# A change to a kernel

A Trainium2 kernel in raw Bass. Each change is traced through the code before it is run; then its result is given, and at the end why.

## The inputs

From the reference program:

~~~python
kernel_name = 'mk_dlrm_tower_d1_rec_r8_6eff44'
~~~

The reference program's inputs, by name, type and shape:

~~~text
r_dense_output: float32 [2048, 128]
ids: int32 [2048, 26]
tbl_0: float32 [1000, 128]
tbl_1: float32 [1000, 128]
tbl_2: float32 [12500, 128]
tbl_3: float32 [1000, 128]
tbl_4: float32 [1000, 128]
tbl_5: float32 [1250, 128]
tbl_6: float32 [1000, 128]
tbl_7: float32 [125000, 128]
tbl_8: float32 [12500, 128]
tbl_9: float32 [1000, 128]
tbl_10: float32 [1000, 128]
tbl_11: float32 [12500, 128]
tbl_12: float32 [12500, 128]
tbl_13: float32 [1000, 128]
tbl_14: float32 [1250, 128]
tbl_15: float32 [1000, 128]
tbl_16: float32 [1000, 128]
tbl_17: float32 [12500, 128]
tbl_18: float32 [1250, 128]
tbl_19: float32 [1000, 128]
tbl_20: float32 [1250, 128]
tbl_21: float32 [1000, 128]
tbl_22: float32 [1250, 128]
tbl_23: float32 [1000, 128]
tbl_24: float32 [1000, 128]
tbl_25: float32 [1250, 128]
W_top1: float32 [607, 512]
b_top1: float32 [512]
W_top2: float32 [512, 256]
b_top2: float32 [256]
W_top3: float32 [256, 1]
~~~

## The kernel

This version passes the check below. Lines that stand in the diff are not repeated here, as marked.

~~~python
import concourse.bass as bass
from concourse import mybir
from contextlib import ExitStack
P = 128
QUAD = 32
B, D = 2048, 128
SPARSE = 26
F = SPARSE + 1
PAIRS = F * (F - 1) // 2
G = F - 1
N1, N2 = 512, 256
TILES = 2
CHUNK = TILES * P
CHUNKS = B // CHUNK
BANK = 512
LOOKUPS = [1, 2, 4, 5, 7, 10, 20]
VOCAB, VK = 1000, 8
VP = VOCAB // VK
U = len(LOOKUPS)
PARTS = 2
ONEHOTS = 3
# ... lines 22 to 27 stand in the diff
assert sorted(XSLOTS + LOOKUPS) == list(range(F)) and XSLOTS[0] == 0
FEATURES = [("lookup", 0), ("lookup", 1)]
for n in range(max(NT, U - 2)):
    FEATURES += [(0, n)] * (n < NT) + [("lookup", n + 2)] * (n + 2 < U)
# ... lines 32 to 38 stand in the diff
PG_SAMPLES = BANKS * MB * SQ
PGROUPS = P // PG_SAMPLES
DVE_QUADRANTS, ACT_QUADRANTS = (0, 1, 2), (3,)
MIXED = [("transpose", 0), ("transpose", 1)]
for n in range(max(NT - 2, PGROUPS)):
    MIXED += [("products", n)] * (n < PGROUPS) + [("transpose", n + 2)] * (n + 2 < NT)
KP = -(-PAIRS // P)
NB1, NB2 = N1 // P, N2 // P
def k_rows(i):
    return min(P, PAIRS - i * P)
def packs():
    row = 0
    for p in range(F - 1):
        g = p + 1
        while g < F:
            n = min(F - g, P - row % P)
# ... lines 55 to 61 stand in the diff
def former_use(order, i, c):
    same = [n for n in range(len(order)) if order[n] == order[i]]
    before = [n for n in same if n < i]
    return (before[-1], c) if before else (same[-1], c - 1)
def dlrm_tower(nc, dense, ids, tables, w_top1, b_top1, w_top2, b_top2, w_top3, out):
    fp32 = mybir.dt.float32
    fp32r = mybir.dt.float32r
    fp16 = mybir.dt.float16
    i32 = mybir.dt.int32
    ALU = mybir.AluOpType
    ACT = mybir.ActivationFunctionType
    with ExitStack() as ctx:
        def sbuf(name, shape, dt=fp32):
            return ctx.enter_context(nc.sbuf_tensor(name, shape, dt))
        def psum(name, shape):
            return ctx.enter_context(nc.psum_tensor(name, shape, fp32))
# ... lines 78 to 103 stand in the diff
        tbl = sbuf("tbl", [VP, U, PARTS, VK, D], fp32r)
        rows32 = sbuf("rows32", [VP, VK], i32)
        rows = sbuf("rows", [VP, VK], fp16)
        onehot = [sbuf(f"onehot{i}", [VP, VK, CHUNK], fp32r) for i in range(ONEHOTS)]
        Fps = psum("Fps", [P, MLP_BANK + 2, BANK])
# ... lines 109 to 123 stand in the diff
        consts = sem("consts")
        ident16_ready = sem("ident16_ready")
        rows_ready = sem("rows_ready")
        lidx16_ready = sem("lidx16_ready")
        spread = sem("spread")
        spread_out = sem("spread_out")
        onehot_ready = sem("onehot_ready")
        looked_up = sem("looked_up")
# ... lines 132 to 143 stand in the diff
        l2_done = sem("l2_done")
        h2_ready = sem("h2_ready")
        l3_done = sem("l3_done")
        y_ready = sem("y_ready")
        y_stored = sem("y_stored")
        def t_count(c, h, t):
            return (c * TILES + h) * NT + t + 1
        def p_count(c, h, k):
            return (c * TILES + h) * PGROUPS + k + 1
        def products_of_quadrant(c, h, k, q):
            b0 = h * P + k * PG_SAMPLES
            dst = I[0:G, :, b0:b0 + PG_SAMPLES].rearrange("p g (a m s) -> p a m s g", a=BANKS, m=MB)
            src = Gps[QUAD * q:QUAD * q + G, k % 2, :, 0:MB * SQ * G].rearrange(
                "p a (m s g) -> p a m s g", m=MB, s=SQ)
            return dst[:, :, :, q, :], src[:, :, :, q, :]
        def pack_piece(eng, piece, first, n_samples):
            p, g, n, row = piece
            at = row % P
            samples = slice(first, first + n_samples)
            return eng.dma_start(XP[at:at + n, row // P, samples], I[p:p + 1, g - 1:g - 1 + n, samples])
# ... lines 164 to 221 stand in the diff
                pack_last(h)
        @block.gpsimd
        def _(pool):
            pool.memset(ident[:, :], 0.0).then_inc(consts, 1)
            pool.iota(rows32[:, :], pattern=[[1, VK]], base=0, channel_multiplier=VK).then_inc(consts, 1)
            pool.wait_ge(consts, 2)
            pool.affine_select(out=ident[:, :], in_=ident[:, :], compare_op=ALU.not_equal, fill=1.0,
                               base=0, pattern=[[-1, P]], channel_multiplier=1).then_inc(consts, 1)
            def gather_tile(c, h):
                pool.wait_ge(idx_landed[h], (c + 1) * 16)
                pool.sem_inc(gathers_begun, 1)
                for t, slots in enumerate(TGROUPS):
                    for s in slots:
                        if s:
                            pool.indirect_dma_start(
                                X[h][:, XSLOTS.index(s), :], None, tables[s - 1][:, :],
                                bass.IndirectOffsetOnAxis(idx[h][:, s - 1:s], 0)).then_inc(x_landed[h][t], 16)
            gather_tile(0, 0)
            gather_tile(0, 1)
# ... lines 241 to 259 stand in the diff
                    act.wait_ge(xd_ready, c * TILES)
                act.wait_ge(looked_up, c * U + u + 1)
                src = Fps[:, FILL_BANK[FILL_ORDER.index(("lookup", u))], 0:CHUNK].rearrange("d (h b) -> d h b", h=TILES)
                act.activation(XT[:, :, :, LOOKUPS[u]], src, ACT.Copy).then_inc(lookups_out, 1)
            def transpose_out(c, h, t):
                act.wait_ge(transposed, t_count(c, h, t))
                slots = TGROUPS[t]
                act.activation(XT[:, h, :, step_slice(slots)],
                               Fps[:, FILL_BANK[FILL_ORDER.index((h, t))], 0:len(slots) * P].rearrange(
                                   "d (f b) -> d b f", f=len(slots)), ACT.Copy).then_inc(transposes_out, 1)
            def features_out(c, first=False):
                for kind, n in FEATURES:
                    if kind == "lookup":
                        lookup_out(c, n, first)
                    else:
                        transpose_out(c, 0, n)
            def pairs_out(c, h, k):
                if h == 0 and k == 0 and not (isinstance(c, int) and c == 0):
                    act.wait_ge(packed, 16 * len(PACKS) * c)
                act.wait_ge(products_done, p_count(c, h, k))
                for q in ACT_QUADRANTS:
                    dst, src = products_of_quadrant(c, h, k, q)
                    last = act.activation(dst, src, ACT.Copy)
                last.then_inc(pairs_act, 1)
            def tile1_and_pairs_out(c):
                for what, n in MIXED:
                    if what == "transpose":
# ... lines 287 to 353 stand in the diff
                index = lidx_all[0:VP, u:u + 1, :].to_broadcast([VP, VK, CHUNK])
                row = rows[:, :].unsqueeze(2).to_broadcast([VP, VK, CHUNK])
                dve.tensor_tensor(onehot[u % ONEHOTS][:, :, :], index, row, ALU.is_equal
                                  ).then_inc(onehot_ready, 1)
            def one_hots(c, first=False):
                for u in range(ONEHOTS, U):
                    one_hot(c, u, first)
            def dense_out(c, h, first=False):
# ... lines 362 to 368 stand in the diff
                dve.wait_ge(products_done, p_count(c, h, k))
                for q in DVE_QUADRANTS:
# ... lines 371 to 378 stand in the diff
                    one_hot(c, u)
# ... lines 380 to 386 stand in the diff
                dve.wait_ge(tbl_hi, u + 1)
                dve.tensor_tensor(tbl[:, u, 1, :, :], tbl32[u % STAGES], tbl[:, u, 0, :, :],
# ... lines 389 to 439 stand in the diff
                    pe.wait_ge(lookups_out, c0 * U + n + 1)
                else:
                    pe.wait_ge(transposes_out, t_count(c0, kind, n))
            def look_up(c, u, first):
                i = FILL_ORDER.index(("lookup", u))
                wait_for_bank(c, i)
                pe.wait_ge(onehot_ready, c * U + u + 1)
                if first:
                    pe.wait_ge(tbl_lo, u + 1)
                for k in range(VK):
                    for part in range(PARTS):
                        last = pe.matmul(Fps[:, FILL_BANK[i], 0:CHUNK], tbl[:, u, part, k, :], onehot[u % ONEHOTS][:, k, :],
                                         start=(k == 0 and part == 0), stop=(k == VK - 1 and part == PARTS - 1))
                last.then_inc(looked_up, 1)
            def transpose_group(c, h, t):
                i = FILL_ORDER.index((h, t))
                slots = TGROUPS[t]
                if t == 0:
                    pe.wait_ge(dense_landed[h], 16 * (c + 1))
                pe.wait_ge(x_landed[h][t], 16 * sum(s > 0 for s in slots) * (c + 1))
                wait_for_bank(c, i)
                for n, s in enumerate(slots):
                    last = pe.transpose(Fps[:, FILL_BANK[i], n * P:(n + 1) * P], X[h][:, XSLOTS.index(s), :], ident[:, :])
                last.then_inc(transposed, 1)
            def features(c, first=False):
                for kind, n in FEATURES:
                    if kind == "lookup":
                        look_up(c, n, first)
                    else:
                        transpose_group(c, 0, n)
            def products(c, h, k, first=False):
                if k == 0:
                    pe.wait_ge(lookups_out, (c + 1) * U)
                    pe.wait_ge(transposes_out, t_count(c, h, NT - 1))
                if not (first and k < 2):
                    pe.wait_ge(pairs_dve, p_count(c, h, k) - 2)
                    pe.wait_ge(pairs_act, p_count(c, h, k) - 2)
                for m in range(BANKS * MB):
                    b = k * PG_SAMPLES + m * SQ
                    at = (m % MB) * SQ * G
                    last = pe.matmul(Gps[:, k % 2, m // MB, at:at + SQ * G],
                                     XT[:, h, b:b + SQ, :], XT[:, h, b:b + SQ, 1:F], start=True, stop=True)
                last.then_inc(products_done, 1)
            def tile1_and_products(c, first=False):
                for what, n in MIXED:
                    if what == "transpose":
# ... lines 486 to 564 stand in the diff
    import numpy as _np
    import concourse.bacc as _bacc
    from concourse import mybir as _mybir
    from concourse.bass_utils import run_bass_kernel_spmd as _run
    nc = _bacc.Bacc("TRN2", target_bir_lowering=False, num_devices=1)
    arrays, args = {}, []
    for name in _INS:
        a = _np.ascontiguousarray(inputs[name])
        arrays[f"in_{name}_dram"] = a
        args.append(nc.dram_tensor(f"in_{name}_dram", a.shape, _mybir.dt.from_np(a.dtype), kind="ExternalInput").ap())
    out = nc.dram_tensor("out_0_dram", (B, 1), _mybir.dt.float32, kind="ExternalOutput").ap()
    dlrm_tower(nc, args[0], args[1], args[2:2 + SPARSE], *args[2 + SPARSE:], out)
    r = _run(nc, [arrays], core_ids=[0])
    return r.results[0]["out_0_dram"]
~~~

## The check

Each version is built for the chip and then run in the instruction-level simulator with its race detector on. The run must end, and the outputs must be finite and agree with the reference within bounds. A version can fail by a data race, a semaphore race, a deadlock, NaN or inf, wrong values, a read of memory that it has not written, or a refusal by the build. The simulator fills memory that was never written with NaN and refuses most reads of bytes that still belong to an earlier tile. The race detector takes semaphore waits and drains, with what follows from them, as order. Queue order serves between TensorE's matmuls and transposes, except in the row-tile case below; on another engine it does not order a compute instruction's write after an earlier compute instruction's read, whatever the distance. It also counts as data races, when nothing orders them, two engines on one PSUM bank and 32-partition quadrant, reads included; two matmuls from different row tiles of one tiling mode into one bank and quadrant; and two Pool instructions in which different Q7 cores both read or both write the same 16 partitions, the cores being counted from each operand's start partition. A wait on an engine's compute instruction covers its earlier compute instructions. Most reads of SBUF or PSUM bytes last written under another tensor's name are refused, padding included.

## Change 1, to the kernel above

~~~diff
--- before.py
+++ after.py
@@ -22,6 +22,15 @@
 SG = BANK // CHUNK
 SGROUPS = [list(range(u, min(U, u + SG))) for u in range(0, U, SG)]
 NS = len(SGROUPS)
+ID_RUNS = []
+for u in range(U):
+    if u and LOOKUPS[u] == LOOKUPS[u - 1] + 1:
+        ID_RUNS[-1][1] += 1
+    else:
+        ID_RUNS.append([u, 1])
+LATER_TILES = B // P - TILES
+TURNED = BANK // P
+TURNS = [range(t, min(LATER_TILES, t + TURNED)) for t in range(0, LATER_TILES, TURNED)]
 TGROUPS = [[0, 3, 6, 9], [8, 11, 14, 17], [12, 15, 18, 21], [13, 16, 19, 22], [23, 24, 25, 26]]
 NT = len(TGROUPS)
 XSLOTS = [s for slots in TGROUPS for s in slots]
@@ -32,7 +41,6 @@
 FILL_ORDER = FEATURES + [(1, t) for t in range(NT)]
 FILL_BANK = [i % 4 for i in range(len(FEATURES))] + [t % 2 for t in range(NT)]
 MLP_BANK = 2
-STEPS = [(c, 0, CHUNK) for c in range(CHUNKS - 1)] + [(CHUNKS - 1, h * P, P) for h in range(TILES)]
 SQ = P // QUAD
 MB = 4
 BANKS = 2
@@ -55,7 +63,10 @@
             yield p, g, n, row
             g, row = g + n, row + n
 PACKS = list(packs())
+PAIR_BLOCKS = [(slice(0, P), slice(0, KP - 1)), (slice(0, k_rows(KP - 1)), slice(KP - 1, KP))]
 POOL_PACKS = range(1, len(PACKS), 3)
+SP_LAST_PACKS = [n for n in range(len(PACKS)) if n not in POOL_PACKS]
+IDX_AFTER = 2 * len(PACKS) // 3
 def step_slice(slots):
     step = slots[1] - slots[0] if len(slots) > 1 else 1
     return slice(slots[0], slots[-1] + 1, step)
@@ -78,26 +89,33 @@
         def sem(name):
             return ctx.enter_context(nc.semaphore(name))
         idx = [sbuf(f"idx{h}", [P, SPARSE], i32) for h in range(TILES)]
-        lidx = sbuf("lidx", [P, TILES, SPARSE], i32)
         lidx16 = sbuf("lidx16", [P, TILES, SPARSE], fp16)
+        later_ids = sbuf("later_ids", [P, LATER_TILES, SPARSE], i32)
+        later_ids16 = sbuf("later_ids16", [P, LATER_TILES, U], fp16)
+        turned_ids = nc.dram_tensor("turned_ids", (U, B - CHUNK), fp16, kind="Internal").ap()
         lidx_all = sbuf("lidx_all", [P, U, CHUNK], fp16)
         X = [sbuf(f"X{h}", [P, len(XSLOTS), D]) for h in range(TILES)]
         XT = sbuf("XT", [D, TILES, P, QUAD])
-        XD = sbuf("XD", [D, CHUNK])
+        XD = sbuf("XD", [D, PARTS, CHUNK], fp32r)
         scratch = sbuf("scratch", [P, G * CHUNK])
         I = scratch[0:QUAD, :].rearrange("p (g b) -> p g b", g=G)
         STAGES = G * CHUNK // (VK * D)
         tbl32 = [scratch[0:VP, i * VK * D:(i + 1) * VK * D].rearrange("p (k d) -> p k d", k=VK)
                  for i in range(STAGES)]
         XP = sbuf("XP", [P, KP, CHUNK])
-        W1 = sbuf("W1", [P, KP, N1])
-        W1D = sbuf("W1D", [D, 2, N1])
+        XPR = sbuf("XPR", [P, PARTS, KP, CHUNK], fp32r)
+        W1 = sbuf("W1", [P, PARTS, KP, N1], fp32r)
+        W1D = sbuf("W1D", [D, PARTS, N1], fp32r)
         W2 = sbuf("W2", [P, NB1, N2])
         W3 = sbuf("W3", [P, NB2])
         b1 = sbuf("b1", [P, NB1])
         b2 = sbuf("b2", [P, NB2])
         h1 = sbuf("h1", [P, NB1, CHUNK])
         h2 = sbuf("h2", [P, NB2, CHUNK])
+        NH = N1 // TILES
+        w1_in = [XP[:, :, :], h1[:, 0:KP, :]]
+        w1d_in = [scratch[:, STAGES * VK * D:STAGES * VK * D + N1], h2[:, :, :].rearrange("p m b -> p (m b)")]
+        ids_on_rows = h1[0:U, :, :].rearrange("u k b -> u (k b)").bitcast(fp16)
         y = sbuf("y", [1, CHUNK])
         ident = sbuf("ident", [P, P])
         ident16 = sbuf("ident16", [P, P], fp16)
@@ -109,15 +127,23 @@
         Hps = Fps[:, MLP_BANK:MLP_BANK + 2, :]
         Gps = psum("Gps", [P, 2, BANKS, BANK])
         idx_landed = [sem(f"idx_landed{h}") for h in range(TILES)]
-        lidx_landed = sem("lidx_landed")
+        later_ids_landed = sem("later_ids_landed")
+        later_ids_ready = sem("later_ids_ready")
+        ids_turned = sem("ids_turned")
+        ids_turned_out = sem("ids_turned_out")
+        ids_in_dram = sem("ids_in_dram")
+        spread_landed = sem("spread_landed")
         dense_landed = [sem(f"dense_landed{h}") for h in range(TILES)]
         x_landed = [[sem(f"x_landed{h}_{t}") for t in range(NT)] for h in range(TILES)]
         gathers_begun = sem("gathers_begun")
         tbl_landed = [sem(f"tbl_landed{i}") for i in range(STAGES)]
         tbl_hi = sem("tbl_hi")
         tbl_lo = sem("tbl_lo")
-        w1_landed = sem("w1_landed")
+        w1_landed = [sem(f"w1_landed{i}") for i in range(2)]
         w1d_landed = sem("w1d_landed")
+        w1_hi = sem("w1_hi")
+        w1d_hi = sem("w1d_hi")
+        w1_lo = sem("w1_lo")
         w1d_summed = sem("w1d_summed")
         mlp_landed = sem("mlp_landed")
         pads_zeroed = sem("pads_zeroed")
@@ -132,12 +158,14 @@
         transposed = sem("transposed")
         lookups_out = sem("lookups_out")
         transposes_out = sem("transposes_out")
+        xd_hi = sem("xd_hi")
         xd_ready = sem("xd_ready")
+        xp_hi = sem("xp_hi")
+        xp_ready = sem("xp_ready")
         products_done = sem("products_done")
         pairs_dve = sem("pairs_dve")
         pairs_act = sem("pairs_act")
         packed = sem("packed")
-        packed_last = [sem(f"packed_last{h}") for h in range(TILES)]
         packed_by_pool = sem("packed_by_pool")
         l1_done = sem("l1_done")
         h1_ready = sem("h1_ready")
@@ -164,58 +192,66 @@
         block = ctx.enter_context(nc.Block())
         @block.sync
         def _(sp):
-            def load_tile(c, h, first=False):
-                part = bass.ds(c * CHUNK + h * P if first else sp.snap(c * CHUNK + h * P), P)
-                if not first:
-                    sp.wait_ge(transposed, t_count(c - 1, h, NT - 1))
+            def load_tile(c, h):
+                part = bass.ds(sp.snap(c * CHUNK + h * P), P)
+                sp.wait_ge(transposed, t_count(c - 1, h, NT - 1))
                 sp.dma_start(idx[h][:, :], ids[part, :]).then_inc(idx_landed[h], 16)
                 sp.dma_start(X[h][:, 0, :], dense[part, :]).then_inc(dense_landed[h], 16)
-            def load_lookup_indices(c, first=False):
-                part = bass.ds(c * CHUNK if first else sp.snap(c * CHUNK), CHUNK)
-                if not first:
-                    sp.wait_ge(lidx16_ready, c)
-                sp.dma_start(lidx[:, :, :], ids[part, :].rearrange("(t p) f -> p t f", p=P)
-                             ).then_inc(lidx_landed, 16)
-            def pack(c):
+            def spread_lookup_indices(c):
+                samples = bass.ds(sp.snap((c - 1) * CHUNK), CHUNK)
+                sp.wait_ge(onehot_ready, c * U)
+                sp.dma_start(lidx_all[0:VP, :, :], turned_ids[:, samples].partition_broadcast(VP)
+                             ).then_inc(spread_landed, 16)
+            def pack(c, between=None):
                 sp.wait_ge(pairs_dve, p_count(c, 1, PGROUPS - 1))
                 sp.wait_ge(pairs_act, p_count(c, 1, PGROUPS - 1))
-                for piece in PACKS:
+                for n, piece in enumerate(PACKS):
+                    if between and n == IDX_AFTER:
+                        between()
                     pack_piece(sp, piece, 0, CHUNK).then_inc(packed, 16)
             def pack_last(h):
-                if h == 0:
-                    sp.wait_ge(l1_done, (CHUNKS - 1) * NB1)
+                sp.wait_ge(xp_ready, CHUNKS - 1)
                 sp.wait_ge(pairs_dve, p_count(CHUNKS - 1, h, PGROUPS - 1))
                 sp.wait_ge(pairs_act, p_count(CHUNKS - 1, h, PGROUPS - 1))
-                for n, piece in enumerate(PACKS):
-                    if h == 0 or n not in POOL_PACKS:
-                        pack_piece(sp, piece, h * P, P).then_inc(packed_last[h], 16)
-            load_tile(0, 0, True)
-            load_lookup_indices(0, True)
+                for n in SP_LAST_PACKS:
+                    pack_piece(sp, PACKS[n], h * P, P).then_inc(packed, 16)
+            for h in range(TILES):
+                sp.dma_start(idx[h][:, :], ids[h * P:(h + 1) * P, :]).then_inc(idx_landed[h], 16)
+            sp.dma_start(X[0][:, 0, :], dense[0:P, :]).then_inc(dense_landed[0], 16)
             for u in range(U):
                 if u >= STAGES:
                     sp.wait_ge(tbl_lo, u - STAGES + 1)
                 sp.dma_start(tbl32[u % STAGES], tables[LOOKUPS[u] - 1].rearrange("(p k) d -> p k d", k=VK)
                              ).then_inc(tbl_landed[u % STAGES], 16)
                 if u == 1:
-                    load_tile(0, 1, True)
-                    load_lookup_indices(1)
-            sp.dma_start(W1[:, 0:KP - 1, :], w_top1[D:D + (KP - 1) * P, :].rearrange("(k p) n -> p k n", p=P)
-                         ).then_inc(w1_landed, 16)
-            sp.dma_start(W1[0:k_rows(KP - 1), KP - 1, :], w_top1[D + (KP - 1) * P:D + PAIRS, :]
-                         ).then_inc(w1_landed, 16)
+                    sp.dma_start(X[1][:, 0, :], dense[P:2 * P, :]).then_inc(dense_landed[1], 16)
+                    sp.dma_start(later_ids[:, :, :], ids[CHUNK:B, :].rearrange("(t p) f -> p t f", p=P)
+                                 ).then_inc(later_ids_landed, 16)
             for k in range(2):
-                sp.dma_start(W1D[:, k, :], w_top1[k * (D + PAIRS):k * (D + PAIRS) + D, :]).then_inc(w1d_landed, 16)
+                sp.dma_start(w1d_in[k], w_top1[k * (D + PAIRS):k * (D + PAIRS) + D, :]).then_inc(w1d_landed, 16)
+            def load_w1(half):
+                cols = slice(half * NH, (half + 1) * NH)
+                sp.dma_start(w1_in[half][:, 0:KP - 1, :],
+                             w_top1[D:D + (KP - 1) * P, cols].rearrange("(k p) n -> p k n", p=P)
+                             ).then_inc(w1_landed[half], 16)
+                sp.dma_start(w1_in[half][0:k_rows(KP - 1), KP - 1, :], w_top1[D + (KP - 1) * P:D + PAIRS, cols]
+                             ).then_inc(w1_landed[half], 16)
+            load_w1(0)
             sp.dma_start(W2[:, :, :], w_top2.rearrange("(k p) n -> p k n", p=P)).then_inc(mlp_landed, 16)
             with nc.allow_non_contiguous_dma(reason="1024 values in all, once"):
                 sp.dma_start(b1[:, :], b_top1.rearrange("(k p) -> p k", p=P)).then_inc(mlp_landed, 16)
                 sp.dma_start(b2[:, :], b_top2.rearrange("(k p) -> p k", p=P)).then_inc(mlp_landed, 16)
                 sp.dma_start(W3[:, :], w_top3.rearrange("(k p) o -> p (k o)", p=P)).then_inc(mlp_landed, 16)
+            sp.wait_ge(ids_turned_out, len(TURNS))
+            sp.dma_start(turned_ids, ids_on_rows[:, 0:B - CHUNK]).then_inc(ids_in_dram, 16)
             load_tile(1, 0)
+            sp.wait_ge(ids_in_dram, 16)
+            spread_lookup_indices(1)
+            load_w1(1)
             load_tile(1, 1)
             with sp.Fori(1, CHUNKS - 1) as c:
-                load_lookup_indices(c + 1)
-                pack(c - 1)
-                load_tile(c + 1, 0)
+                pack(c - 1, between=lambda: load_tile(c + 1, 0))
+                spread_lookup_indices(c + 1)
                 load_tile(c + 1, 1)
             pack(CHUNKS - 2)
             for h in range(TILES):
@@ -241,19 +277,26 @@
             with pool.Fori(1, CHUNKS) as c:
                 gather_tile(c, 0)
                 gather_tile(c, 1)
-            pool.wait_ge(pairs_dve, p_count(CHUNKS - 1, 1, PGROUPS - 1))
-            pool.wait_ge(pairs_act, p_count(CHUNKS - 1, 1, PGROUPS - 1))
-            for n in POOL_PACKS:
-                pack_piece(pool, PACKS[n], P, P).then_inc(packed_by_pool, 16)
+            for h in range(TILES):
+                pool.wait_ge(xp_ready, CHUNKS - 1)
+                pool.wait_ge(pairs_dve, p_count(CHUNKS - 1, h, PGROUPS - 1))
+                pool.wait_ge(pairs_act, p_count(CHUNKS - 1, h, PGROUPS - 1))
+                for n in POOL_PACKS:
+                    pack_piece(pool, PACKS[n], h * P, P).then_inc(packed_by_pool, 16)
         @block.scalar
         def _(act):
-            def spread_indices_out(c):
+            def indices_out():
                 for o, us in enumerate(SGROUPS):
-                    act.wait_ge(spread, c * NS + o + 1)
+                    act.wait_ge(spread, o + 1)
                     n = len(us)
                     act.activation(lidx_all[:, us[0]:us[0] + n, :],
                                    Hps[:, o % 2, 0:n * CHUNK].rearrange("p (u b) -> p u b", u=n),
                                    ACT.Copy).then_inc(spread_out, 1)
+            def later_indices_out():
+                for o, ts in enumerate(TURNS):
+                    act.wait_ge(ids_turned, o + 1)
+                    act.activation(ids_on_rows[:, ts[0] * P:(ts[-1] + 1) * P],
+                                   Hps[0:U, o % 2, 0:len(ts) * P], ACT.Copy).then_inc(ids_turned_out, 1)
             def lookup_out(c, u, first):
                 if u == 0 and not first:
                     act.wait_ge(products_done, p_count(c - 1, 1, PGROUPS - 1))
@@ -287,67 +330,74 @@
                         transpose_out(c, 1, n)
                     else:
                         pairs_out(c, 0, n)
-            def mlp_out(step, n_samples=CHUNK, first_row=None):
+            def layers_out(c):
                 for n in range(NB1):
-                    act.wait_ge(l1_done, step * NB1 + n + 1)
-                    act.activation(h1[:, n, 0:n_samples], Hps[:, n % 2, 0:n_samples], ACT.Relu,
-                                   bias=b1[:, n:n + 1]).then_inc(h1_ready, 1)
+                    act.wait_ge(l1_done, c * NB1 + n + 1)
+                    act.activation(h1[:, n, :], Hps[:, n % 2, 0:CHUNK], ACT.Relu, bias=b1[:, n:n + 1]
+                                   ).then_inc(h1_ready, 1)
                 for m in range(NB2):
-                    act.wait_ge(l2_done, step * NB2 + m + 1)
-                    act.activation(h2[:, m, 0:n_samples], Hps[:, m, 0:n_samples], ACT.Relu,
-                                   bias=b2[:, m:m + 1]).then_inc(h2_ready, 1)
-                if first_row is None:
-                    first_row = act.snap(step * CHUNK)
-                if not (isinstance(step, int) and step == 0):
-                    act.wait_ge(y_stored, step * 16)
-                act.wait_ge(l3_done, step + 1)
-                act.activation(y[:, 0:n_samples], Hps[0:1, 0, 0:n_samples], ACT.Copy).then_inc(y_ready, 1)
-                act.wait_ge(y_ready, step + 1)
-                act.dma_start(out[bass.ds(first_row, n_samples), :].rearrange("b o -> o b"),
-                              y[:, 0:n_samples]).then_inc(y_stored, 16)
+                    act.wait_ge(l2_done, c * NB2 + m + 1)
+                    act.activation(h2[:, m, :], Hps[:, m, 0:CHUNK], ACT.Relu, bias=b2[:, m:m + 1]
+                                   ).then_inc(h2_ready, 1)
+            def result_out(c):
+                fixed = isinstance(c, int)
+                first_row = c * CHUNK if fixed else act.snap(c * CHUNK)
+                if not (fixed and c == 0):
+                    act.wait_ge(y_stored, c * 16)
+                act.wait_ge(l3_done, c + 1)
+                act.activation(y[:, :], Hps[0:1, 0, 0:CHUNK], ACT.Copy).then_inc(y_ready, 1)
+                act.wait_ge(y_ready, c + 1)
+                act.dma_start(out[bass.ds(first_row, CHUNK), :].rearrange("b o -> o b"), y[:, :]
+                              ).then_inc(y_stored, 16)
+            def tile1_pairs_and_result_out(c):
+                pairs_out(c, 1, 0)
+                result_out(c - 1)
+                for k in range(1, PGROUPS):
+                    pairs_out(c, 1, k)
             for u in range(U):
                 act.wait_ge(tbl_landed[u % STAGES], 16 * (u // STAGES + 1))
                 act.activation(tbl[:, u, 0, :, :], tbl32[u % STAGES], ACT.Copy).then_inc(tbl_hi, 1)
                 if u == 0:
-                    spread_indices_out(0)
+                    indices_out()
             features_out(0, True)
-            spread_indices_out(1)
+            later_indices_out()
+            act.wait_ge(w1d_summed, 1)
             tile1_and_pairs_out(0)
+            for half in range(2):
+                act.wait_ge(w1_landed[half], 2 * 16)
+                cols = slice(half * NH, (half + 1) * NH)
+                for part in PAIR_BLOCKS:
+                    act.activation(W1[part[0], 0, part[1], cols], w1_in[half][part], ACT.Copy).then_inc(w1_hi, 1)
             for k in range(PGROUPS):
                 pairs_out(0, 1, k)
             features_out(1)
-            spread_indices_out(2)
             tile1_and_pairs_out(1)
             act.wait_ge(mlp_landed, 4 * 16)
-            mlp_out(0, first_row=0)
+            layers_out(0)
             with act.Fori(2, CHUNKS - 1) as c:
-                for k in range(PGROUPS):
-                    pairs_out(c - 1, 1, k)
+                tile1_pairs_and_result_out(c - 1)
                 features_out(c)
-                spread_indices_out(c + 1)
                 tile1_and_pairs_out(c)
-                mlp_out(c - 1)
-            for k in range(PGROUPS):
-                pairs_out(CHUNKS - 2, 1, k)
+                layers_out(c - 1)
+            tile1_pairs_and_result_out(CHUNKS - 2)
             features_out(CHUNKS - 1)
-            mlp_out(CHUNKS - 2, first_row=(CHUNKS - 2) * CHUNK)
             for k in range(PGROUPS):
                 pairs_out(CHUNKS - 1, 0, k)
             for t in range(NT):
                 transpose_out(CHUNKS - 1, 1, t)
             for k in range(PGROUPS):
                 pairs_out(CHUNKS - 1, 1, k)
-            for step in range(CHUNKS - 1, len(STEPS)):
-                chunk, first, n_samples = STEPS[step]
-                mlp_out(step, n_samples, chunk * CHUNK + first)
-            act.wait_ge(y_stored, len(STEPS) * 16)
+            for c in range(CHUNKS - 2, CHUNKS):
+                layers_out(c)
+                result_out(c)
+            act.wait_ge(y_stored, CHUNKS * 16)
         @block.vector
         def _(dve):
-            def convert_indices(c):
-                dve.wait_ge(lidx_landed, (c + 1) * 16)
-                dve.tensor_copy(lidx16[:, :, :], lidx[:, :, :]).then_inc(lidx16_ready, 1)
             def one_hot(c, u, first=False):
-                dve.wait_ge(spread_out, c * NS + u // SG + 1)
+                if first:
+                    dve.wait_ge(spread_out, u // SG + 1)
+                else:
+                    dve.wait_ge(spread_landed, 16 * c)
                 if not (first and u < ONEHOTS):
                     former, c0 = former_use([n % ONEHOTS for n in range(U)], u, c)
                     dve.wait_ge(looked_up, c0 * U + former + 1)
@@ -362,7 +412,25 @@
                 if h == 0 and not first:
                     dve.wait_ge(l1_done, c * NB1)
                 dve.wait_ge(transposes_out, t_count(c, h, 0))
-                dve.tensor_copy(XD[:, h * P:(h + 1) * P], XT[:, h, :, 0]).then_inc(xd_ready, 1)
+                x, samples = XT[:, h, :, 0], slice(h * P, (h + 1) * P)
+                dve.tensor_copy(XD[:, 0, samples], x).then_inc(xd_hi, 1)
+                dve.wait_ge(xd_hi, c * TILES + h + 1)
+                dve.tensor_tensor(XD[:, 1, samples], x, XD[:, 0, samples], ALU.subtract).then_inc(xd_ready, 1)
+            def split_pairs(c, first=False):
+                if isinstance(c, int) and c == CHUNKS - 1:
+                    dve.wait_ge(packed, 16 * (len(PACKS) * c + TILES * len(SP_LAST_PACKS)))
+                    dve.wait_ge(packed_by_pool, 16 * TILES * len(POOL_PACKS))
+                else:
+                    dve.wait_ge(packed, 16 * len(PACKS) * (c + 1))
+                if not first:
+                    dve.wait_ge(l1_done, c * NB1)
+                for rows_, steps in PAIR_BLOCKS:
+                    dve.tensor_copy(XPR[rows_, 0, steps, :], XP[rows_, steps, :]).then_inc(xp_hi, 1)
+                for n, (rows_, steps) in enumerate(PAIR_BLOCKS):
+                    dve.wait_ge(xp_hi, c * 2 + n + 1)
+                    last = dve.tensor_tensor(XPR[rows_, 1, steps, :], XP[rows_, steps, :], XPR[rows_, 0, steps, :],
+                                             ALU.subtract)
+                last.then_inc(xp_ready, 1)
             def pairs_out(c, h, k):
                 if h == 0 and k == 0 and not (isinstance(c, int) and c == 0):
                     dve.wait_ge(packed, 16 * len(PACKS) * c)
@@ -371,8 +439,10 @@
                     dst, src = products_of_quadrant(c, h, k, q)
                     last = dve.tensor_copy(dst, src)
                 last.then_inc(pairs_dve, 1)
-            def tile_pairs_out(c, h):
+            def tile_pairs_out(c, h, split=False, first=False):
                 for k in range(PGROUPS):
+                    if split and k == PGROUPS - 1:
+                        split_pairs(c - 1, first)
                     pairs_out(c, h, k)
             def first_one_hots(c):
                 for u in range(ONEHOTS):
@@ -380,7 +450,10 @@
             dve.memset(XT[:, :, :, F:QUAD], 0.0).then_inc(pads_zeroed, 1)
             dve.wait_ge(consts, 3)
             dve.tensor_copy(ident16[:, :], ident[:, :]).then_inc(ident16_ready, 1)
-            convert_indices(0)
+            for h in range(TILES):
+                dve.wait_ge(idx_landed[h], 16)
+                last = dve.tensor_copy(lidx16[:, h, :], idx[h][:, :])
+            last.then_inc(lidx16_ready, 1)
             dve.tensor_copy(rows[:, :], rows32[:, :]).then_inc(rows_ready, 1)
             dve.wait_ge(rows_ready, 1)
             for u in range(U):
@@ -389,51 +462,82 @@
                                   ALU.subtract).then_inc(tbl_lo, 1)
                 if u < ONEHOTS:
                     one_hot(0, u, True)
+            one_hots(0, True)
+            dve.wait_ge(later_ids_landed, 16)
+            for u, n in ID_RUNS:
+                f = LOOKUPS[u] - 1
+                last = dve.tensor_copy(later_ids16[:, :, u:u + n], later_ids[:, :, f:f + n])
+            last.then_inc(later_ids_ready, 1)
             dve.wait_ge(w1d_landed, 2 * 16)
-            dve.tensor_tensor(W1D[:, 0, :], W1D[:, 0, :], W1D[:, 1, :], ALU.add).then_inc(w1d_summed, 1)
-            one_hots(0, True)
-            convert_indices(1)
+            dve.tensor_tensor(w1d_in[1], w1d_in[0], w1d_in[1], ALU.add).then_inc(w1d_summed, 1)
+            dve.wait_ge(w1d_summed, 1)
             tile_pairs_out(0, 0)
+            dve.tensor_copy(W1D[:, 0, :], w1d_in[1]).then_inc(w1d_hi, 1)
+            dve.wait_ge(w1d_hi, 1)
+            dve.tensor_tensor(W1D[:, 1, :], w1d_in[1], W1D[:, 0, :], ALU.subtract).then_inc(w1_lo, 1)
+            for half in range(2):
+                cols = slice(half * NH, (half + 1) * NH)
+                for n, part in enumerate(PAIR_BLOCKS):
+                    dve.wait_ge(w1_hi, half * 2 + n + 1)
+                    dve.tensor_tensor(W1[part[0], 1, part[1], cols], w1_in[half][part], W1[part[0], 0, part[1], cols],
+                                      ALU.subtract).then_inc(w1_lo, 1)
             first_one_hots(1)
             dense_out(0, 0, True)
-            with dve.Fori(1, CHUNKS - 1) as c:
+            tile_pairs_out(0, 1)
+            dense_out(0, 1)
+            one_hots(1)
+            tile_pairs_out(1, 0, split=True, first=True)
+            first_one_hots(2)
+            dense_out(1, 0)
+            with dve.Fori(2, CHUNKS - 1) as c:
                 tile_pairs_out(c - 1, 1)
                 dense_out(c - 1, 1)
                 one_hots(c)
-                convert_indices(c + 1)
-                tile_pairs_out(c, 0)
+                tile_pairs_out(c, 0, split=True)
                 first_one_hots(c + 1)
                 dense_out(c, 0)
             tile_pairs_out(CHUNKS - 2, 1)
             dense_out(CHUNKS - 2, 1)
             one_hots(CHUNKS - 1)
+            tile_pairs_out(CHUNKS - 1, 0, split=True)
+            tile_pairs_out(CHUNKS - 1, 1)
             for h in range(TILES):
-                tile_pairs_out(CHUNKS - 1, h)
                 dense_out(CHUNKS - 1, h)
+            split_pairs(CHUNKS - 1)
         @block.tensor
         def _(pe):
-            def spread_indices(c):
-                pe.wait_ge(lidx16_ready, c + 1)
-                if not (isinstance(c, int) and c == 0):
-                    pe.wait_ge(lookups_out, c * U)
-                    pe.wait_ge(transposes_out, t_count(c - 1, 0, NT - 1))
+            def spread_indices():
+                pe.wait_ge(lidx16_ready, 1)
                 for o, us in enumerate(SGROUPS):
                     if o >= 2:
-                        pe.wait_ge(spread_out, c * NS + o - 1)
+                        pe.wait_ge(spread_out, o - 1)
                     for u in us:
                         for h in range(TILES):
                             at = (u - us[0]) * CHUNK + h * P
                             index = lidx16[:, h, LOOKUPS[u] - 1:LOOKUPS[u]].to_broadcast([P, P])
                             last = pe.matmul(Hps[:, o % 2, at:at + P], index, ident16[:, :], start=True, stop=True)
                     last.then_inc(spread, 1)
+            def turn_indices():
+                pe.wait_ge(later_ids_ready, 1)
+                pe.wait_ge(lookups_out, U)
+                pe.wait_ge(transposes_out, NT)
+                for o, ts in enumerate(TURNS):
+                    if o >= 2:
+                        pe.wait_ge(ids_turned_out, o - 1)
+                    for n, t in enumerate(ts):
+                        last = pe.matmul(Hps[0:U, o % 2, n * P:(n + 1) * P], later_ids16[:, t, :], ident16[:, :],
+                                         start=True, stop=True)
+                    last.then_inc(ids_turned, 1)
             def wait_for_bank(c, i):
                 former, c0 = former_use(FILL_BANK, i, c)
                 if isinstance(c0, int) and c0 < 0 and FILL_BANK[i] < MLP_BANK:
                     return
                 kind, n = FILL_ORDER[former]
                 if FILL_BANK[i] >= MLP_BANK and former > i:
-                    if isinstance(c, int) and c < 2:
-                        pe.wait_ge(spread_out, (c + 1) * NS)
+                    if isinstance(c, int) and c == 0:
+                        pe.wait_ge(spread_out, NS)
+                    elif isinstance(c, int) and c == 1:
+                        pe.wait_ge(ids_turned_out, len(TURNS))
                     else:
                         pe.wait_ge(y_ready, c - 1)
                 elif kind == "lookup":
@@ -486,79 +590,70 @@
                         transpose_group(c, 1, n)
                     else:
                         products(c, 0, n, first)
-            def mlp(step, chunk, first=0, n_samples=CHUNK):
-                h = (first + n_samples) // P - 1
-                if n_samples == CHUNK:
-                    pe.wait_ge(packed, 16 * len(PACKS) * (step + 1))
-                elif h == 0:
-                    pe.wait_ge(packed_last[0], 16 * len(PACKS))
-                else:
-                    pe.wait_ge(packed_last[1], 16 * (len(PACKS) - len(POOL_PACKS)))
-                    pe.wait_ge(packed_by_pool, 16 * len(POOL_PACKS))
-                pe.wait_ge(xd_ready, chunk * TILES + h + 1)
-                samples = slice(first, first + n_samples)
+            def layers(c):
+                pe.wait_ge(xp_ready, c + 1)
+                pe.wait_ge(xd_ready, (c + 1) * TILES)
                 for n in range(NB1):
-                    if n == 0 and not (isinstance(step, int) and step >= CHUNKS - 2):
-                        pe.wait_ge(spread_out, (step + 3) * NS)
-                    elif n == 0:
-                        pe.wait_ge(y_ready, step)
-                        pe.wait_ge(lookups_out, CHUNKS * U)
-                        pe.wait_ge(transposes_out, t_count(CHUNKS - 1, 0, NT - 1))
                     if n >= 2:
-                        pe.wait_ge(h1_ready, step * NB1 + n - 1)
+                        pe.wait_ge(h1_ready, c * NB1 + n - 1)
                     cols = slice(n * P, (n + 1) * P)
-                    for i in range(KP):
-                        pe.matmul(Hps[:, n % 2, 0:n_samples], W1[0:k_rows(i), i, cols], XP[0:k_rows(i), i, samples],
-                                  start=(i == 0), stop=False)
-                    pe.matmul(Hps[:, n % 2, 0:n_samples], W1D[:, 0, cols], XD[:, samples],
-                              start=False, stop=True).then_inc(l1_done, 1)
+                    for wp, xp in ((0, 0), (1, 0), (0, 1)):
+                        pe.matmul(Hps[:, n % 2, 0:CHUNK], W1D[:, wp, cols], XD[:, xp, :],
+                                  start=(wp == xp), stop=False)
+                        for i in range(KP):
+                            last = pe.matmul(Hps[:, n % 2, 0:CHUNK], W1[0:k_rows(i), wp, i, cols],
+                                             XPR[0:k_rows(i), xp, i, :], start=False, stop=(xp == 1 and i == KP - 1))
+                    last.then_inc(l1_done, 1)
                 for m in range(NB2):
-                    pe.wait_ge(h1_ready, (step + 1) * NB1 - (1 - m))
+                    pe.wait_ge(h1_ready, (c + 1) * NB1 - (1 - m))
                     for k in range(NB1):
                         if m == 0 and k == NB1 - 1:
-                            pe.wait_ge(h1_ready, (step + 1) * NB1)
-                        last = pe.matmul(Hps[:, m, 0:n_samples], W2[:, k, m * P:(m + 1) * P], h1[:, k, 0:n_samples],
+                            pe.wait_ge(h1_ready, (c + 1) * NB1)
+                        last = pe.matmul(Hps[:, m, 0:CHUNK], W2[:, k, m * P:(m + 1) * P], h1[:, k, :],
                                          start=(k == 0), stop=(k == NB1 - 1))
                     last.then_inc(l2_done, 1)
-                pe.wait_ge(h2_ready, (step + 1) * NB2)
+            def result(c):
+                pe.wait_ge(h2_ready, (c + 1) * NB2)
                 for m in range(NB2):
-                    last = pe.matmul(Hps[0:1, 0, 0:n_samples], W3[:, m:m + 1], h2[:, m, 0:n_samples],
+                    last = pe.matmul(Hps[0:1, 0, 0:CHUNK], W3[:, m:m + 1], h2[:, m, :],
                                      start=(m == 0), stop=(m == NB2 - 1))
                 last.then_inc(l3_done, 1)
+            def tile1_products_and_result(c):
+                products(c, 1, 0)
+                result(c - 1)
+                for k in range(1, PGROUPS):
+                    products(c, 1, k)
             pe.wait_ge(ident16_ready, 1)
-            spread_indices(0)
+            spread_indices()
             features(0, True)
-            spread_indices(1)
+            turn_indices()
             pe.wait_ge(pads_zeroed, 1)
             tile1_and_products(0, True)
             for k in range(PGROUPS):
                 products(0, 1, k)
             features(1)
-            spread_indices(2)
             tile1_and_products(1)
-            pe.wait_ge(w1_landed, 2 * 16)
-            pe.wait_ge(w1d_summed, 1)
+            pe.wait_ge(w1_lo, 1 + 2 * len(PAIR_BLOCKS))
             pe.wait_ge(mlp_landed, 4 * 16)
-            mlp(0, 0)
+            layers(0)
             with pe.Fori(2, CHUNKS - 1) as c:
-                for k in range(PGROUPS):
-                    products(c - 1, 1, k)
+                tile1_products_and_result(c - 1)
                 features(c)
-                spread_indices(c + 1)
                 tile1_and_products(c)
-                mlp(c - 1, c - 1)
-            for k in range(PGROUPS):
-                products(CHUNKS - 2, 1, k)
+                layers(c - 1)
+            tile1_products_and_result(CHUNKS - 2)
             features(CHUNKS - 1)
-            mlp(CHUNKS - 2, CHUNKS - 2)
             for k in range(PGROUPS):
                 products(CHUNKS - 1, 0, k)
             for t in range(NT):
                 transpose_group(CHUNKS - 1, 1, t)
             for k in range(PGROUPS):
                 products(CHUNKS - 1, 1, k)
-            for step in range(CHUNKS - 1, len(STEPS)):
-                mlp(step, *STEPS[step])
+            layers(CHUNKS - 2)
+            result(CHUNKS - 2)
+            pe.wait_ge(y_ready, CHUNKS - 1)
+            layers(CHUNKS - 1)
+            result(CHUNKS - 1)
 _INS = (['r_dense_output', 'ids'] + [f'tbl_{i}' for i in range(SPARSE)]
         + ['W_top1', 'b_top1', 'W_top2', 'b_top2', 'W_top3'])
 def kernel(**inputs):
~~~

### Trace

**Step 1. Hunks in order.**
- Constants: `ID_RUNS`, `LATER_TILES`, `TURNS` added. `STEPS` goes. `PAIR_BLOCKS`, `SP_LAST_PACKS`, `IDX_AFTER` come.
- Buffers: `lidx` goes. `later_ids`, `later_ids16`, DRAM `turned_ids`, `XPR` come. `XD`, `W1`, `W1D` become fp32r pairs. `w1_in` aliases `XP` and `h1`, `w1d_in` aliases the `scratch` tail and `h2`, `ids_on_rows` aliases `h1`.
- Semaphores: new ones for these stages. `packed_last` and `lidx_landed` go.
- SP: ids loaded once, turned, stored to DRAM, then broadcast per chunk. `load_tile` moves inside `pack`.
- Pool: packs a third of the pieces for both last tiles.
- ACT: converts W1, turns ids. `mlp_out` splits into `layers_out` and `result_out`.
- DVE: splits XD, XP, W1 into high and low parts.
- PE: `turn_indices`, three-product layer 1, and `result` deferred past `products(c,1,0)`.

**Step 2. Shapes.** CHUNKS=8, G=26, PAIRS=351, KP=3, `k_rows(2)`=95, PGROUPS=4, NT=5, U=7, NS=4. `STAGES`=6656/1024=6, so `w1d_in[0]` is scratch columns 6144..6656, exactly the end. `NH`=256, so `w1_in[1]=h1[:,0:3,:]` matches `XP`. `ids_on_rows` has 2048 fp16 columns and 1792 are used. TURNS hold 4, 4, 4, 2 tiles, at most 512 columns, one bank. All views stay within their own named tensors.

**Step 3. Space.** tbl 57344, onehot 24576, X 20480, XT 32768, scratch 26624, W1 12288, XPR 6144, W1D, W2 and h1 4096 each, lidx_all 3584, XP 3072, XD and h2 2048 each, later ids 1652, y 1024, small ones about 1200. The sum is near 207100 against about 212992. The margin is above 5 KiB.

**Step 4. Turned ids.** Does the order of samples survive? Runs are [0,2],[2,2],[4,1],[5,1],[6,1], copying columns 0-1, 3-4, 6, 9, 19, which equal `LOOKUPS[u]-1`. The matmul against the identity gives `[7,128]` at column t*128+p, which is sample 256+t*128+p. Chunk c reads `(c - 1) * CHUNK`, up to 1792 for c=7. The values are below 1000 and exact in fp16. Sources are written first: `later_ids_ready` precedes the matmul, and all 1792 columns precede the store.

**Step 5. PSUM banks 2 and 3 at the start.** `turn_indices` waits `lookups_out` 7 and `transposes_out` 5, so features(0) are evacuated. The third turn waits `ids_turned_out` 1, the fourth 2. features(1) reuses those banks after `pe.wait_ge(ids_turned_out, len(TURNS))`. features(0) waits `spread_out` 4. No same-bank overlap remains.

**Step 6. Staging in `h1`.** ACT writes ids there. SP waits `ids_turned_out` 4, stores, then waits `ids_in_dram` 16 before `load_w1(1)`, so the overwrite follows the store's read. ACT and DVE read the weights. Could `layers_out(0)` overwrite them early? DVE's subtraction waits `w1_hi`, PE waits `w1_lo` 5 (1+4), and ACT waits `l1_done` 1. That chain covers both readers, and `h2` likewise.

**Step 7. Staging in `XP` and scratch.** `pack(0)` waits `pairs_dve` and `pairs_act` for (0,1,3). DVE's W1 subtraction and ACT's W1 copies stand before their pairs_out(0,1,·), so they are covered. Scratch is overwritten by pairs(0,0): ACT has `act.wait_ge(w1d_summed, 1)`, and DVE waits for it too, covering its own reads. DVE's `tbl_hi` waits bring in ACT's reads of `tbl32`.

**Step 8. XP, XPR.** split_pairs(c) waits `packed` 16·len·(c+1) and `l1_done` 4c. The first trip has no earlier XPR reader. pack(c+1) needs pairs (c+1,1,3), later on DVE than split_pairs(c), which sits before pairs (c+1,0,3). So XP is read before it is rewritten. Same-engine write after read on XPR goes through `xp_ready`, PE, `l1_done`. High to low is ordered by `xp_hi` 2c+n+1. Block 2 uses rows 0..94, all packed.

**Step 9. XD.** dense_out(c,0) waits `l1_done` 4c; dense_out(c,1) follows it. `xd_hi` reaches 2c+h+1 before the subtraction. ACT's rewrite of XT in the next chunk waits `xd_ready` 2c.

**Step 10. `lidx_all`.** spread(c) waits `onehot_ready` 7c, after the last one-hot of chunk c-1. one_hot(c) waits `spread_landed` 16c. Only one broadcast is in flight at a time, so partial counts cannot mix. The initial `idx` read by DVE is ordered before load_tile(1,h) through `lidx16_ready`, PE and `transposed`.

**Step 11. Deferred result.** In trip c=2: PE runs products(1,1,0), result(0), products(1,1,1..3), features(2); ACT runs pairs(1,1,0), result_out(0) and the rest in the same order. features(2) waits `y_ready` 1, so bank 2 and, through earlier ACT work, bank 3 are free. layers(1) follows that, and products(2,0,0) has waited for the evacuated features. At the end, layers(6) follows features(7) with `y_ready` 6, and layers(7) has `pe.wait_ge(y_ready, CHUNKS - 1)`. Within layers, n=2 waits h1_ready 4c+1, m=0 waits 4c+3, m=1 4c+4. result waits both h2.

**Step 12. Cycles.** Can SP's `between` block the packs? load_tile(c+1,0) waits `transposed` of (c,0,4). features(c) needs one_hots(c), which precede DVE's wait for `packed`, and `y_ready` c-1, whose layers used split_pairs(c-2), one chunk earlier. No cycle. spread(c+1) needs one_hots(c), also before. DVE's dense_out(c,0) waits layers(c-1), which need split_pairs(c-1) and dense_out(c-1,1), both earlier on DVE. At the start, DVE and ACT wait for `load_w1(1)`. SP reaches it after `transposed` 5, onehots 7 and turned ids, none of which depends on pairs (0,1).

**Step 13. Last chunk.** split_pairs(7) wants `packed` 16(7·len+2·SP pieces) and all Pool pieces, both halves. Both packers wait `xp_ready` 7 and pairs (7,h). dense_out(7) and the split wait `l1_done` 28, from layers(6), which needs only `xp_ready` 7 and `xd_ready` 14. It ends.

**Step 14. Arithmetic and legality.** Layer 1 starts only at (0,0) and stops at (0,1), i=2. It sums high·high, low·high, high·low; the dropped low·low is tiny. Operands are fp32r on both sides, N=256, one bank. DVE's two SBUF inputs start at partition 0 throughout. The Trainium skill asks that two such inputs share a start quadrant, which holds. The transfers keep their dtype, so HWDGE is allowed; as the Trainium skill says, only a full 16 means landed, and every wait uses full counts.

**Step 15. Weighing.** No fault was found. The riskiest access is `load_w1(1)` over the turned ids in `h1`, closed by `sp.wait_ge(ids_in_dram, 16)`; next is the later overwrite of that staging, closed by the `w1_lo` 5 wait. Residual doubt lies in builder details such as the bitcast view and the DRAM broadcast. The forecast is a pass.

Verdict before the run: it passes the check (chance of passing: 83 in 100).

### Result

The version passed the check.

## Why change 1 passed

A near version failed with a data race:

~~~text
RaceCondition: Single-core race (core 0)
WRITE(scratch) without proper synchronization with prior op READ(scratch) which is DVE instruction #25, but this WRITE is only synchronized with DVE instructions through #24.
Prior Instruction I-1001 : DVE TensorTensor wait:S[w1d_landed]>=32 out=[dt.float32@h2_set:[[512, 128], [1, 512]]] in=[dt.float32@scratch_set+6144:[[6656, 128], [1, 512]], dt.float32@h2_set:[[512, 128], [1, 512]]] op=AluOpType.add  update:S[w1d_summed]++1
Current Instruction I-1003 : DVE TensorCopy wait:S[products_done]>=1 out=[dt.float32@scratch_set:[[6656, 26], [4, 8], [256, 26]]] in=[dt.float32@Gps_set:[[2048, 26], [512, 2], [104, 4], [1, 26]]] 
~~~

From that version to this one:

~~~diff
--- before.py
+++ after.py
@@ -471,6 +471,6 @@
             dve.wait_ge(w1d_landed, 2 * 16)
             dve.tensor_tensor(w1d_in[1], w1d_in[0], w1d_in[1], ALU.add).then_inc(w1d_summed, 1)
+            dve.wait_ge(w1d_summed, 1)
             tile_pairs_out(0, 0)
-            dve.wait_ge(w1d_summed, 1)
             dve.tensor_copy(W1D[:, 0, :], w1d_in[1]).then_inc(w1d_hi, 1)
             dve.wait_ge(w1d_hi, 1)
~~~

It holds because every read of the staged weights ends before the bytes are reused. The easiest break was `scratch`: `w1d_in[0]` is columns 6144 to 6656, and `I` views the same tensor with g=24 and g=25 on those columns. `tile_pairs_out(0, 0)` therefore overwrites, on partitions 0 to 25, part of what the W1D add has just read. Both are DVE instructions, and by the check's stated rule queue order there does not order a write after an earlier read.

`dve.wait_ge(w1d_summed, 1)` standing directly before `tile_pairs_out(0, 0)` closes it; ACT has the same wait before `tile1_and_pairs_out(0)`.

In the near version that wait stood after `tile_pairs_out(0, 0)`, so it came too late to guard the add's read of `w1d_in[0]` against these writes. The message names exactly this pair: the TensorTensor reading `scratch_set+6144` and the TensorCopy to `scratch_set` that waits only `S[products_done]>=1`. Counting DVE instructions gives 24 up to the last `later_ids16` copy and 25 for the add. PE's wait on `later_ids_ready` likely supplies "through #24". The simulator pass settles nothing about the chip.

The trace in hindsight. The forecast was right. Step 7 decided it: it names the reuse of scratch by pairs(0,0) and both `w1d_summed` waits. The weighing ranked the `h1` staging as riskiest instead, while the near version's failure was on scratch. One step is false. Step 13 says layers(6) "needs only `xp_ready` 7 and `xd_ready` 14"; reaching `l1_done` 28 also needs `h1_ready` 25 and 26, from `pe.wait_ge(h1_ready, c * NB1 + n - 1)` at n=2 and n=3. The conclusion there stands, since ACT's `layers_out(6)` supplies them. The pass settles in the simulator the doubts about the bitcast view and the DRAM broadcast. The condition Step 9 rests on, `if u == 0 and not first:` above `act.wait_ge(xd_ready, c * TILES)`, is printed in the diff.

To carry over. When a staging buffer is aliased onto a working buffer, check that a semaphore wait that covers the last read, or on one engine an explicit drain, stands before the first write that reuses it, even when both run on DVE. A wait placed after that write protects only later accesses.
